# Router logits of the last three chunks computed straight into token-major layout, with a reordered TensorE prologue

A Trainium2 kernel in raw Bass, reviewed for correctness before it was run.

## The reference

~~~python
import numpy as np
import jax
import jax.numpy as jnp
def _softmax(x, axis=-1):
    return jax.nn.softmax(x, axis=axis)
def _gelu(x):
    return jax.nn.gelu(x, approximate=True)
def _silu(x):
    return jax.nn.silu(x)
def _sigmoid(x):
    return jax.nn.sigmoid(x)
def _layernorm(x, axis=-1, eps=1e-05):
    m = jnp.mean(x, axis=axis, keepdims=True)
    v = jnp.var(x, axis=axis, keepdims=True)
    return (x - m) / jnp.sqrt(v + eps)
def _scatter_add(tgt, idx, src, axis=0):
    return tgt.at[idx].add(src)
def _segment_sum(src, seg, n):
    return jax.ops.segment_sum(src, seg, n)
kernel_name = 'mk_recurrent_d2_jaxref_r8_615867'
def setup_inputs(seed: int=0):
    np.random.seed(seed)
    _w = jnp.asarray
    def _L0_attn_setup():
        import jax, jax.numpy as jnp
        import numpy as np
        B, T, D, S = (4, 512, 256, 256)
        EPS = 1e-05
        def _rmsnorm(x, w, eps):
            var = jnp.mean(jnp.square(x), axis=-1, keepdims=True)
            return x * jax.lax.rsqrt(var + eps) * w
        def _linear_scan(f, z):
            def step(h, fz):
                f_t, z_t = fz
                h = f_t * h + z_t
                return (h, h)
            h0 = jnp.zeros((f.shape[0], f.shape[2]), dtype=f.dtype)
            fT = jnp.swapaxes(f, 0, 1)
            zT = jnp.swapaxes(z, 0, 1)
            _, hs = jax.lax.scan(step, h0, (fT, zT))
            return jnp.swapaxes(hs, 0, 1)
        key = jax.random.key(seed)
        ks = jax.random.split(key, 10)
        sd = 1.0 / np.sqrt(D)
        ss = 1.0 / np.sqrt(S)
        return {'x': jax.random.normal(ks[0], (B, T, D), dtype=jnp.float32), 'rms_w': jnp.ones((D,), dtype=jnp.float32), 'Wf_w': jax.random.uniform(ks[1], (S, D), minval=-sd, maxval=sd, dtype=jnp.float32), 'Wf_b': jax.random.uniform(ks[2], (S,), minval=-sd, maxval=sd, dtype=jnp.float32), 'Wzg_w': jax.random.uniform(ks[3], (S, D), minval=-sd, maxval=sd, dtype=jnp.float32), 'Wz_w': jax.random.uniform(ks[4], (S, D), minval=-sd, maxval=sd, dtype=jnp.float32), 'Wga_w': jax.random.uniform(ks[5], (S, D), minval=-sd, maxval=sd, dtype=jnp.float32), 'Wgb_w': jax.random.uniform(ks[6], (S, D), minval=-sd, maxval=sd, dtype=jnp.float32), 'Wout_w': jax.random.uniform(ks[7], (D, S), minval=-ss, maxval=ss, dtype=jnp.float32), 'Wout_b': jax.random.uniform(ks[8], (D,), minval=-ss, maxval=ss, dtype=jnp.float32)}
    _L0_attn_in = _L0_attn_setup()
    def _L0_ffn_setup():
        import jax, jax.numpy as jnp
        import numpy as np
        D_MODEL = 256
        D_FF = 1024
        N_EXPERTS = 4
        B, S = (2, 256)
        key = jax.random.key(seed)
        ks = jax.random.split(key, 6)
        scale = 0.02
        return {'hidden_states': jax.random.normal(ks[0], (B, S, D_MODEL), dtype=jnp.float32), 'Wr': jax.random.normal(ks[1], (D_MODEL, N_EXPERTS), dtype=jnp.float32) * scale, 'br': jnp.zeros((N_EXPERTS,), dtype=jnp.float32), 'Wg': jax.random.normal(ks[2], (N_EXPERTS, D_MODEL, D_FF), dtype=jnp.float32) * scale, 'Wu': jax.random.normal(ks[3], (N_EXPERTS, D_MODEL, D_FF), dtype=jnp.float32) * scale, 'Wd': jax.random.normal(ks[4], (N_EXPERTS, D_FF, D_MODEL), dtype=jnp.float32) * scale}
    _L0_ffn_in = _L0_ffn_setup()
    def _L1_attn_setup():
        import jax, jax.numpy as jnp
        import numpy as np
        BATCH, L = (2, 128)
        D_MODEL, D_INNER, D_STATE, DT_RANK, K = (256, 512, 16, 128, 4)
        def _reference_tuple_inner(hidden_states, W_in, conv_w, conv_b, W_x, W_dt, b_dt, A_log, D, W_out, b_out):
            b, l, _ = hidden_states.shape
            xz = jnp.einsum('bld,ed->bel', hidden_states, W_in)
            x, z = jnp.split(xz, 2, axis=1)
            conv_state = x[:, :, -K:]
            xc = jax.lax.conv_general_dilated(x, conv_w[:, None, :], window_strides=(1,), padding=[(K - 1, 0)], feature_group_count=D_INNER, dimension_numbers=('NCH', 'OIH', 'NCH'))
            xc = jax.nn.silu(xc + conv_b[None, :, None])
            x_dbl = jnp.einsum('bdl,ed->ble', xc, W_x)
            dt, Bm, Cm = jnp.split(x_dbl, [DT_RANK, DT_RANK + D_STATE], axis=-1)
            dt = jnp.einsum('blr,dr->bdl', dt, W_dt)
            delta = jax.nn.softplus(dt + b_dt[None, :, None])
            A = -jnp.exp(A_log)
            def step(state, inp):
                d_t, b_t, c_t, u_t = inp
                dA = jnp.exp(d_t[..., None] * A)
                state = dA * state + (d_t * u_t)[..., None] * b_t[:, None, :]
                y_t = jnp.einsum('bdn,bn->bd', state, c_t)
                return (state, y_t)
            xs = (delta.transpose(2, 0, 1), Bm.transpose(1, 0, 2), Cm.transpose(1, 0, 2), xc.transpose(2, 0, 1))
            init = jnp.zeros((b, D_INNER, D_STATE), delta.dtype)
            last_state, ys = jax.lax.scan(step, init, xs)
            y = ys.transpose(1, 2, 0) + D[None, :, None] * xc
            y = y * jax.nn.silu(z)
            out = jnp.einsum('bdl,ed->ble', y, W_out) + b_out
            return (out, conv_state, last_state)
        key = jax.random.key(seed)
        ks = jax.random.split(key, 9)
        g = lambda i, shape, s: jax.random.normal(ks[i], shape, jnp.float32) * s
        A_log = jnp.log(jnp.broadcast_to(jnp.arange(1, D_STATE + 1, dtype=jnp.float32), (D_INNER, D_STATE)))
        return {'hidden_states': g(0, (BATCH, L, D_MODEL), 1.0), 'W_in': g(1, (2 * D_INNER, D_MODEL), 0.02), 'conv_w': g(2, (D_INNER, K), 0.2), 'conv_b': g(3, (D_INNER,), 0.02), 'W_x': g(4, (DT_RANK + 2 * D_STATE, D_INNER), 0.02), 'W_dt': g(5, (D_INNER, DT_RANK), 0.02), 'b_dt': g(6, (D_INNER,), 0.02), 'A_log': A_log, 'D': jnp.ones((D_INNER,), jnp.float32), 'W_out': g(7, (D_MODEL, D_INNER), 0.02), 'b_out': g(8, (D_MODEL,), 0.02)}
    _L1_attn_in = _L1_attn_setup()
    def _L1_ffn_setup():
        import jax, jax.numpy as jnp
        import numpy as np
        def binarize_weight(w):
            alpha = jnp.mean(jnp.abs(w), axis=tuple(range(1, w.ndim)), keepdims=True)
            bw = jnp.where(w >= 0, 1.0, -1.0) * alpha
            return jax.lax.stop_gradient(bw - w) + w
        key = jax.random.key(seed)
        k1, k2, k3 = jax.random.split(key, 3)
        in_features, out_features = (256, 256)
        x = jax.random.normal(k1, (8, 256, in_features), dtype=jnp.float32)
        std = np.sqrt(2.0 / out_features).astype(np.float32)
        weight = jax.random.normal(k2, (out_features, in_features), dtype=jnp.float32) * std
        bias = jax.random.normal(k3, (out_features,), dtype=jnp.float32) * 0.01
        return {'x': x, 'weight': weight, 'bias': bias}
    _L1_ffn_in = _L1_ffn_setup()
    _d = {'L0_attn_x': _L0_attn_in['x'], 'L0_attn_rms_w': _L0_attn_in['rms_w'], 'L0_attn_Wf_w': _L0_attn_in['Wf_w'], 'L0_attn_Wf_b': _L0_attn_in['Wf_b'], 'L0_attn_Wzg_w': _L0_attn_in['Wzg_w'], 'L0_attn_Wz_w': _L0_attn_in['Wz_w'], 'L0_attn_Wga_w': _L0_attn_in['Wga_w'], 'L0_attn_Wgb_w': _L0_attn_in['Wgb_w'], 'L0_attn_Wout_w': _L0_attn_in['Wout_w'], 'L0_attn_Wout_b': _L0_attn_in['Wout_b'], 'L0_ffn_Wr': _L0_ffn_in['Wr'], 'L0_ffn_br': _L0_ffn_in['br'], 'L0_ffn_Wg': _L0_ffn_in['Wg'], 'L0_ffn_Wu': _L0_ffn_in['Wu'], 'L0_ffn_Wd': _L0_ffn_in['Wd'], 'L1_attn_W_in': _L1_attn_in['W_in'], 'L1_attn_conv_w': _L1_attn_in['conv_w'], 'L1_attn_conv_b': _L1_attn_in['conv_b'], 'L1_attn_W_x': _L1_attn_in['W_x'], 'L1_attn_W_dt': _L1_attn_in['W_dt'], 'L1_attn_b_dt': _L1_attn_in['b_dt'], 'L1_attn_A_log': _L1_attn_in['A_log'], 'L1_attn_D': _L1_attn_in['D'], 'L1_attn_W_out': _L1_attn_in['W_out'], 'L1_attn_b_out': _L1_attn_in['b_out'], 'L1_ffn_weight': _L1_ffn_in['weight'], 'L1_ffn_bias': _L1_ffn_in['bias']}
    _x0 = _d['L0_attn_x']
    _d['L0_attn_x'] = jax.random.normal(jax.random.fold_in(jax.random.key(seed), 1), (2, 2048, 256), dtype=_x0.dtype)
    del _x0
    return _d
def reference(L0_attn_x, L0_attn_rms_w, L0_attn_Wf_w, L0_attn_Wf_b, L0_attn_Wzg_w, L0_attn_Wz_w, L0_attn_Wga_w, L0_attn_Wgb_w, L0_attn_Wout_w, L0_attn_Wout_b, L0_ffn_Wr, L0_ffn_br, L0_ffn_Wg, L0_ffn_Wu, L0_ffn_Wd, L1_attn_W_in, L1_attn_conv_w, L1_attn_conv_b, L1_attn_W_x, L1_attn_W_dt, L1_attn_b_dt, L1_attn_A_log, L1_attn_D, L1_attn_W_out, L1_attn_b_out, L1_ffn_weight, L1_ffn_bias):
    def _L0_attn_ref(x, rms_w, Wf_w, Wf_b, Wzg_w, Wz_w, Wga_w, Wgb_w, Wout_w, Wout_b):
        import jax, jax.numpy as jnp
        import numpy as np
        B, T, D, S = (4, 512, 256, 256)
        EPS = 1e-05
        def _rmsnorm(x, w, eps):
            var = jnp.mean(jnp.square(x), axis=-1, keepdims=True)
            return x * jax.lax.rsqrt(var + eps) * w
        def _linear_scan(f, z):
            def step(h, fz):
                f_t, z_t = fz
                h = f_t * h + z_t
                return (h, h)
            h0 = jnp.zeros((f.shape[0], f.shape[2]), dtype=f.dtype)
            fT = jnp.swapaxes(f, 0, 1)
            zT = jnp.swapaxes(z, 0, 1)
            _, hs = jax.lax.scan(step, h0, (fT, zT))
            return jnp.swapaxes(hs, 0, 1)
        residual = x
        xn = _rmsnorm(x, rms_w, EPS)
        ga = jnp.einsum('btd,sd->bts', xn, Wga_w)
        gb = jnp.einsum('btd,sd->bts', xn, Wgb_w)
        out_gate = jax.nn.silu(ga) * gb
        f = jax.nn.sigmoid(jnp.einsum('btd,sd->bts', xn, Wf_w) + Wf_b)
        z = jnp.einsum('btd,sd->bts', xn, Wz_w) * jax.nn.sigmoid(jnp.einsum('btd,sd->bts', xn, Wzg_w))
        h = _linear_scan(f.astype(jnp.bfloat16), z.astype(jnp.bfloat16))
        gated = (out_gate.astype(jnp.bfloat16) * h).astype(jnp.float32)
        y = jnp.einsum('bts,ds->btd', gated, Wout_w) + Wout_b
        return y + residual
    def _L0_ffn_ref(hidden_states, Wr, br, Wg, Wu, Wd):
        import jax, jax.numpy as jnp
        import numpy as np
        D_MODEL = 256
        D_FF = 1024
        N_EXPERTS = 4
        B, S = (2, 256)
        b, s, d = hidden_states.shape
        x = hidden_states.reshape(-1, d)
        logits = x @ Wr + br
        probs = jax.nn.softmax(logits, axis=-1)
        top_w, top_idx = jax.lax.top_k(probs, 1)
        g = jnp.einsum('td,edf->tef', x, Wg)
        u = jnp.einsum('td,edf->tef', x, Wu)
        h = jax.nn.silu(g) * u
        y = jnp.einsum('tef,efd->ted', h, Wd)
        sel = jnp.take_along_axis(y, top_idx[:, :, None], axis=1)[:, 0]
        out = sel * top_w
        return out.reshape(b, s, d)
    def _L1_attn_ref(hidden_states, W_in, conv_w, conv_b, W_x, W_dt, b_dt, A_log, D, W_out, b_out):
        import jax, jax.numpy as jnp
        import numpy as np
        BATCH, L = (2, 128)
        D_MODEL, D_INNER, D_STATE, DT_RANK, K = (256, 512, 16, 128, 4)
        def _reference_tuple_inner(hidden_states, W_in, conv_w, conv_b, W_x, W_dt, b_dt, A_log, D, W_out, b_out):
            b, l, _ = hidden_states.shape
            xz = jnp.einsum('bld,ed->bel', hidden_states, W_in)
            x, z = jnp.split(xz, 2, axis=1)
            conv_state = x[:, :, -K:]
            xc = jax.lax.conv_general_dilated(x, conv_w[:, None, :], window_strides=(1,), padding=[(K - 1, 0)], feature_group_count=D_INNER, dimension_numbers=('NCH', 'OIH', 'NCH'))
            xc = jax.nn.silu(xc + conv_b[None, :, None])
            x_dbl = jnp.einsum('bdl,ed->ble', xc, W_x)
            dt, Bm, Cm = jnp.split(x_dbl, [DT_RANK, DT_RANK + D_STATE], axis=-1)
            dt = jnp.einsum('blr,dr->bdl', dt, W_dt)
            delta = jax.nn.softplus(dt + b_dt[None, :, None])
            A = -jnp.exp(A_log)
            def step(state, inp):
                d_t, b_t, c_t, u_t = inp
                dA = jnp.exp(d_t[..., None] * A)
                state = dA * state + (d_t * u_t)[..., None] * b_t[:, None, :]
                y_t = jnp.einsum('bdn,bn->bd', state, c_t)
                return (state, y_t)
            xs = (delta.transpose(2, 0, 1), Bm.transpose(1, 0, 2), Cm.transpose(1, 0, 2), xc.transpose(2, 0, 1))
            init = jnp.zeros((b, D_INNER, D_STATE), delta.dtype)
            last_state, ys = jax.lax.scan(step, init, xs)
            y = ys.transpose(1, 2, 0) + D[None, :, None] * xc
            y = y * jax.nn.silu(z)
            out = jnp.einsum('bdl,ed->ble', y, W_out) + b_out
            return (out, conv_state, last_state)
        return _reference_tuple_inner(hidden_states, W_in, conv_w, conv_b, W_x, W_dt, b_dt, A_log, D, W_out, b_out)[0]
    def _L1_ffn_ref(x, weight, bias):
        import jax, jax.numpy as jnp
        import numpy as np
        def binarize_weight(w):
            alpha = jnp.mean(jnp.abs(w), axis=tuple(range(1, w.ndim)), keepdims=True)
            bw = jnp.where(w >= 0, 1.0, -1.0) * alpha
            return jax.lax.stop_gradient(bw - w) + w
        bw = binarize_weight(weight)
        return jnp.einsum('bsi,oi->bso', x, bw) + bias
    x = L0_attn_x
    xn = _layernorm(x, axis=-1)
    s = _L0_attn_ref(xn, L0_attn_rms_w, L0_attn_Wf_w, L0_attn_Wf_b, L0_attn_Wzg_w, L0_attn_Wz_w, L0_attn_Wga_w, L0_attn_Wgb_w, L0_attn_Wout_w, L0_attn_Wout_b)
    g = _silu(_L0_ffn_ref(xn, L0_ffn_Wr, L0_ffn_br, L0_ffn_Wg, L0_ffn_Wu, L0_ffn_Wd))
    x = x + s * g
    xn = _layernorm(x, axis=-1)
    s = _L1_attn_ref(xn, L1_attn_W_in, L1_attn_conv_w, L1_attn_conv_b, L1_attn_W_x, L1_attn_W_dt, L1_attn_b_dt, L1_attn_A_log, L1_attn_D, L1_attn_W_out, L1_attn_b_out)
    g = _silu(_L1_ffn_ref(xn, L1_ffn_weight, L1_ffn_bias))
    x = x + s * g
    return x
_drawn_inputs = setup_inputs
def setup_inputs(seed=0):
    import zlib
    import numpy as np
    out = dict(_drawn_inputs(seed))
    spreads = {'L0_attn_rms_w': (1.0, 0.2), 'L0_ffn_br': (0.0, 0.1), 'L1_attn_D': (1.0, 0.2)}
    factors = {}
    for name, (base, spread) in spreads.items():
        noise = np.random.default_rng([zlib.crc32(name.encode()), seed]).standard_normal(out[name].shape)
        drawn = base * np.exp(spread * noise) if base else spread * noise
        out[name] = jnp.asarray(drawn.astype(out[name].dtype))
    for name, factor in factors.items():
        out[name] = (out[name] * factor).astype(out[name].dtype)
    return out
~~~

## The kernel before

This version passed the check below.

Parts that the change does not touch are left out, as marked.

~~~python
from contextlib import ExitStack
import concourse.bass as bass
from concourse import mybir
P = 128
B, T, D = 2, 2048, 256
KB = D // P
TILES = B * T // P
TPC = 4
CH = TPC * P
CPB = T // CH
CHUNKS = B * CPB
TPB = T // P
S0 = 256
SB = S0 // P
NE, FF = 4, 1024
FB = FF // P
HALF = FF // 2
SLOTS = TILES + NE - 1
ROWS = SLOTS + 1
FILL = 3
WIDE = D + 2
TOKENS = B * T
XG_BUFS = 8
BW_TILE = 3
POST_BUFS = 4
DI, DS, DR, KC = 512, 16, 128, 4
DB = DI // P
XR = DR + 2 * DS
EPS = 1e-5
PARTS = 3
B_MIX, B_GATE, B_OUT = range(3)
# ... lines 32 to 36 left out
ALU = mybir.AluOpType
ACT = mybir.ActivationFunctionType
AX_X = mybir.AxisListType.X
PROJ_F, PROJ_ZG, PROJ_Z, PROJ_GA, PROJ_GB = range(5)
UNITS = DS * DB
STATE_BUFS = 4
DBU_BUFS = 3
DA_BUFS = 8
X_STEPS = DB + 2
SOFT_STEPS = 2 * DB
AHEAD = 4
POOL_SPREADS = (4, 7, 10, 11)
SPREAD_LEAD = 4
PE_X = (0, 1, 2, 3, 7, 8, 9, 10)
PE_G = (13, 14, 16, 18)
PE_DT = (21, 23, 24, 26)
PE_DL = (28, 33, 37, 41)
PE_BC = (29, 30, 31, 32)
PE_BT = 47
PE_DUT = (49, 50, 53, 54)
PE_Z = (50, 52, 53, 56, 57, 58, 60, 61)
PE_XN = (60, 62)
PE_YF = (20, 32, 35, 37)
PE_OUT = (39, 40, 43, 44, 46, 47, 48, 49)
PE_SKIP = (9, 10, 11, 12)
ACT_X = (5, 6, 12, 18)
ACT_SILU = 24
ACT_SOFT = (33, 38, 43, 44)
ACT_DUT = (52, 53, 56, 57)
ACT_YF = (30, 35, 40, 41)
DVE_CONV = (3, 4, 5, 6, 7, 8, 9, 11, 12, 13, 14, 15)
DVE_GATE = (8, 9, 10, 11)
DVE_DT = 27
DVE_DELTA = (31, 36, 41, 44)
DVE_BC = 33
DVE_BT = 48
DVE_Z = (53, 58, 59, 62)
DVE_RESULT = (45, 50)
DVE_XN = (61, 63)
POOL_DU = (7, 9, 10, 11)
POOL_RES = (9, 11)
SUM_AT = {(13, 0): 0, (13, 1): 3, (13, 2): 3, (13, 3): 3, (14, 0): 4, (14, 1): 4, (14, 2): 5, (14, 3): 5, (15, 0): 7,
          (15, 1): 7, (15, 2): 8, (15, 3): 8, (0, 0): 13, (0, 1): 13, (0, 2): 14, (0, 3): 14, (1, 0): 14, (1, 1): 15,
          (1, 2): 16, (1, 3): 17}
BANK_OF = {"X0": 0, "X1": 1, "X2": 0, "X3": 1, "G0": 0, "G1": 1, "DT": 0, "DL0": 0, "DL1": 0, "DL2": 0, "DL3": 0,
           "BT": 0, "DUT0": 0, "DUT1": 0, "DUT2": 0, "DUT3": 0, "XN0": 0, "XN1": 0, "YF0": 1, "YF1": 0, "YF2": 1,
           "YF3": 1, "BC": 1, "OUT0": 1, "OUT1": 1, "Z0": 1, "Z1": 1, "Z2": 0, "Z3": 1}
LAST_SPREADS = (4, 7, 10, 11)
LAST_PE_YF = (20, 32, 36, 37)
LAST_PE_OUT = (38, 40, 43, 44, 46, 47, 48, 49)
LAST_ACT_YF = (26, 35, 39, 41)
LAST_RESULT = (45, 50)
LAST_SUMS = {0: (14, 15, 16, 16), 1: (17, 18, 19, 19), 12: (57, 58, 59, 60), 13: (61, 62, 63, 63)}
SUMS_AT = [[] for _ in range(UNITS)]
for n in (*range(DS - 3, DS), *range(DS - 3)):
    for d in range(DB):
        back = n >= DS - 3
        at = SUM_AT[n, d] if (n, d) in SUM_AT else DB * (n + 3) + d
        SUMS_AT[at].append((int(back), n, d))
SUMS_LAST = [[entry for entry in SUMS_AT[u] if entry[0] or entry[1] not in LAST_SUMS] for u in range(UNITS)]
for n, at in LAST_SUMS.items():
    for d in range(DB):
        SUMS_LAST[at[d]].append((0, n, d))
CLAIMED = {"DT": PE_DT[0], "BC": PE_BC[0], "BT": PE_BT}
for h in range(2):
    CLAIMED[f"G{h}"], CLAIMED[f"OUT{h}"], CLAIMED[f"XN{h}"] = PE_G[2 * h], PE_OUT[TPC * h], PE_XN[h]
for d in range(DB):
    CLAIMED[f"X{d}"], CLAIMED[f"Z{d}"], CLAIMED[f"DL{d}"] = PE_X[KB * d], PE_Z[KB * d], PE_DL[d]
    CLAIMED[f"DUT{d}"], CLAIMED[f"YF{d}"] = PE_DUT[d], PE_YF[d]
JOBS = ("X0", "X1", "X2", "X3", "G0", "G1", "DT", "DL0", "DL1", "DL2", "DL3", "YF0", "YF1", "YF2", "YF3", "BC", "OUT0",
        "OUT1", "BT", "DUT0", "DUT1", "DUT2", "DUT3", "Z0", "Z1", "Z2", "Z3", "XN0", "XN1")
CLAIMS = sorted(JOBS, key=lambda name: CLAIMED[name])
FIRST_CLAIMS = {"X0": 0, "X1": 1, "X2": 2, "X3": 3, "Z0": 6, "Z1": 7, "Z2": 4, "Z3": 5, "DT": 0, "DL0": 1, "DL1": 2,
                "DL2": 3, "DL3": 0, "XN0": 6, "XN1": 7, "BC": 6, "BT": 7, "DUT0": 1, "DUT1": 2, "DUT2": 3, "DUT3": 0}
FIRST_PIECES = 2
LAST_TURNED = (6, 7, 4, 5)
WARM = 10
IDLE_PRODUCTS = 12
FIRST_TURN, BANK_A, BANK_B = -2, 6, 7
def claims_of(turn):
    if turn < 0:
        return tuple(FIRST_CLAIMS) if turn == -1 else ("XN0", "XN1")
    needs = {"G": turn < CHUNKS, "Y": 1 <= turn < CHUNKS, "O": 1 <= turn < CHUNKS, "XN": turn < CHUNKS - 2}
    return [name for name in CLAIMS if needs.get(name.rstrip("0123"), needs.get(name[0], turn < CHUNKS - 1))]
def pool_spreads(q):
    return POOL_SPREADS if q + 1 < CHUNKS else LAST_SPREADS
PLACE = {}
count = [0] * 8
for turn in range(FIRST_TURN, CHUNKS + 1):
    for name in claims_of(turn):
        number = FIRST_CLAIMS[name] if turn < 0 else (BANK_A, BANK_B)[BANK_OF[name]]
        PLACE[turn, name] = number, count[number]
        count[number] += 1
def build(nc, a, out):
    with ExitStack() as ctx:
        def sem(name):
            return ctx.enter_context(nc.semaphore(name))
        def sb(stack, name, shape, dt=F32):
            return stack.enter_context(nc.sbuf_tensor(name, shape, dt))
        sorted_x = nc.dram_tensor("sorted_x", (ROWS * P, WIDE), F32).ap()
        c_rows = nc.dram_tensor("c_rows", (CHUNKS, DS, CH), F32).ap()
        x_mix = nc.dram_tensor("x_mix", (TOKENS, 2 * D), F32).ap()
        x1_xn = nc.dram_tensor("x1_xn", (TOKENS, 2 * D), F32).ap()
        x_mix_t = x_mix.rearrange("(p t) d -> p t d", p=P)
        x1_xn_t = x1_xn.rearrange("(p t) d -> p t d", p=P)
        ident = sb(ctx, "ident", [P, P])
        one = sb(ctx, "one", [P, 1])
        w_in = sb(ctx, "w_in", [P, KB, 2 * DI])
        w_x = sb(ctx, "w_x", [P, DB, XR])
        w_dt = sb(ctx, "w_dt", [P, DI])
        w_out = sb(ctx, "w_out", [P, DB, D])
        bwT = sb(ctx, "bwT", [P, KB, D])
        bias_b = sb(ctx, "bias_b", [P, 3, 2, D], BF16)
        ones_b = sb(ctx, "ones_b", [P, P], BF16)
        cols1 = sb(ctx, "cols1", [P, DB, KC + 3])
        negA = sb(ctx, "negA", [P, DB, DS])
        dest_u = sb(ctx, "dest_u", [P, TILES], U32)
        top_w = sb(ctx, "top_w", [P, TILES])
        idx4 = sb(ctx, "idx4", [P, TPC], U32)
        neg_half = sb(ctx, "neg_half", [P, TILES])
        l0 = ExitStack()
        x_sb = sb(l0, "x_sb", [P, TILES, D])
        w_gu = [sb(l0, f"w_gu{i}", [P, 2, KB, FF]) for i in range(2)]
        w_d = sb(l0, "w_d", [P, NE * FB * D])
        w0 = sb(l0, "w0", [P, 5, KB, S0])
        wo_f = sb(l0, "wo_f", [P, SB, D])
        wo_b = sb(l0, "wo_b", [P, 3, SB, D], BF16)
        bias_f = sb(l0, "bias_f", [PARTS, 3 * D + PARTS])
        cols0 = sb(l0, "cols0", [P, 2, 2])
        w_r = sb(l0, "w_r", [P, KB, NE])
        small = sb(l0, "small", [P, 2 * NE + 2 * TILES + SLOTS + 1])
        st0 = sb(l0, "st0", [P, TILES, 6])
        mean0 = sb(l0, "mean0", [P, TILES])
        var0 = sb(l0, "var0", [P, TILES])
        tmp0 = sb(l0, "tmp0", [P, 4, TILES])
        rstd0 = sb(l0, "rstd0", [P, TILES])
        rr0 = sb(l0, "rr0", [P, TILES])
        rt = sb(l0, "rt", [P, 8, TILES, NE])
# ... lines 175 to 179 left out
        xr_st = sb(l0, "xr_st", [P, TPC, D])
        xT = sb(l0, "xT", [P, CHUNKS * KB * CH])
        f_sb = sb(l0, "f_sb", [P, SB, CH], BF16)
        z_sb = sb(l0, "z_sb", [P, SB, CH], BF16)
# ... lines 184 to 209 left out
        hidT = [t.rearrange("p (f t) -> p f t", t=P) for t in
                (xT[:, 0:KB * CH], sg_a[:].rearrange("p s c -> p (s c)"))]
        bw_w, bw_t = gated[:].bitcast(F32), wo_f
        bw_a = sb(l0, "bw_a", [P, KB])
# ... lines 214 to 239 left out
        bank = [ctx.enter_context(nc.psum_tensor(f"bank{i}", [P, 512], F32)) for i in range(8)]
# ... lines 241 to 260 left out
        logits_copied = sem("logits_copied")
        logits_ready = sem("logits_ready")
        shifted = sem("shifted")
        exp_ready = sem("exp_ready")
# ... lines 265 to 270 left out
        xr_turned = sem("xr_turned")
        xrT_ready = sem("xrT_ready")
        proj_ready = sem("proj_ready")
        sig_ready = sem("sig_ready")
# ... lines 275 to 366 left out
        def _(sp):
            for c in range(CHUNKS):
                sp.dma_start(x_sb[:, c * TPC:(c + 1) * TPC, :],
                             a["x"][:, c * TPC:(c + 1) * TPC, :]).then_inc(ld_x[c], 16)
                if c == 1:
                    for t, name in ((ident, "ident"), (w_r, "w_r")):
                        sp.dma_start(t[:], a[name]).then_inc(ld_first, 16)
            for t, name in ((cols0, "cols0"), (tri, "tri"), (small, "small"), (bias_f, "bias_f")):
# ... lines 375 to 443 left out
            for half in range(2):
                lo = half * TPC // 2
                rows = slice(tiles_of(0).start + lo, tiles_of(0).start + lo + TPC // 2)
                sp.dma_start(x_ld[:, lo:lo + TPC // 2, :], x1_xn_t[:, rows, D:2 * D]).then_inc(xn2_first[half], 16)
            load_xn(1)
            store_c(0)
# ... lines 450 to 532 left out
                if 1 <= j <= SLOTS:
                    rstd(j - 1)
                if j >= 2 and j != SLOTS:
                    scatter(j - 2)
            pool.sem_inc(layer0_done, 1)
            pool.wait_ge(layer0_done, 5)
            def make_du(t, d):
                pool.wait_ge(xc_ready, DB * (t + 1) + (DB if t >= 0 else d + 1))
                wait_freed(pool, t, f"DL{d}")
                pool.tensor_tensor(du[:, d, :], delta[(t + 1) % B][:, d, :], xc[:, d, :], ALU.mult).then_inc(du_ready, 1)
            def residual(q, h):
                o_st = g_out[q % B][:, 2 * h:2 * h + 2, :]
                wait_freed(pool, q + 1, f"OUT{h}")
                pool.wait_ge(x1_in, 16 * q + 16)
                pool.tensor_tensor(o_st, o_st, x1[:, 2 * h:2 * h + 2, :], ALU.add).then_inc(out_ready, 1)
            def spread_du(q, n):
                wait_past(pool, dbu_full, unit(q, DB * (n - DBU_BUFS) + DB))
                wait_freed(pool, q - 1, "DUT3")
                if q == 0:
                    wait_freed(pool, -1, "BT")
                at = DS * q + n
                pool.tensor_tensor(dbuT[at % DBU_BUFS][:], duT[q % B][:],
                                   bT[q % B][:, :, n:n + 1].broadcast_to([P, TPC, DI]), ALU.mult).then_inc(dbuT_pool, 1)
            for d in range(DB - 1):
                make_du(-1, d)
            for q in range(CHUNKS):
                for n in range(DS):
                    g = DS * q + n
                    h = hst[n % STATE_BUFS]
                    if g == CHUNKS * DS - 1:
                        break
                    pool.wait_ge(scan_done, unit(q, DB * n + DB))
                    if q < CHUNKS - B:
                        pool.tensor_copy(carry1[q % B][:, n, :], h[:, :, CH - 1]).then_inc(carry_done, 1)
                    pool.wait_ge(c_loaded[n // 2 % 2], 64 * q + 16 * (n // 4 + 1))
                    if q < CHUNKS - B:
                        pool.wait_ge(carry_done, g + 1)
                    c = c_bc[:, n % STATE_BUFS, :].unsqueeze(1).broadcast_to([P, DB, CH])
                    pool.tensor_tensor(h[:], h[:], c, ALU.mult).then_inc(hc_ready, 1)
                    for d in range(DB):
                        if q + 1 < CHUNKS and POOL_DU[d] == n:
                            make_du(q, d)
                    if n + SPREAD_LEAD in pool_spreads(q):
                        spread_du(q, n + SPREAD_LEAD)
                    if 1 <= q < CHUNKS - 1 and n in POOL_RES:
                        residual(q - 1, POOL_RES.index(n))
        @block.scalar
        def _(act):
            def turn_inputs(c, u):
                for k in range(KB):
                    at = (c * KB + k) * CH
                    act.wait_ge(xr_turned, KB * c + k + 1)
                    act.copy(xT[:, at:at + CH], bank[2 * u + k][:]).then_inc(xrT_ready, 1)
            def copy_logits(c, u):
                act.wait_ge(logits_made, c + 1)
                wait_past(act, logits_ready, c - 1)
                act.copy(logitsT[:, u, :], bank[4 + u][0:NE, :]).then_inc(logits_copied, 1)
            turn_inputs(0, 0)
            for c in range(1, CHUNKS):
                turn_inputs(c, c % 2)
                copy_logits(c - 1, (c - 1) % 2)
                if c == CHUNKS // 2 + 1:
                    act.wait_ge(ld_w0, 32)
                    act.wait_ge(ld_small, 16 * 4)
                    for k in range(KB):
                        act.activation(w0[:, :, k, :], w0[:, :, k, :], ACT.Copy,
                                       scale=cols0[:, k, 0:1]).then_inc(w0_scaled, 1)
            copy_logits(CHUNKS - 1, (CHUNKS - 1) % 2)
            def mixer(c):
                for s in range(SB):
                    r = 10 * c + 5 * s
                    act.wait_ge(proj_ready, r + PROJ_F + 1)
                    wait_past(act, gated_ready, SB * c)
                    act.activation(f_sb[:, s, :], bank[2 + PROJ_F][:], ACT.Sigmoid,
                                   bias=cols0[:, s, 1:2]).then_inc(sig_ready, 1)
                    act.wait_ge(proj_ready, r + PROJ_ZG + 1)
                    act.activation(sg_z[:, s, :], bank[2 + PROJ_ZG][:], ACT.Sigmoid).then_inc(sig_ready, 1)
                    act.wait_ge(proj_ready, r + PROJ_GA + 1)
                    act.activation(sg_a[:, s, :], bank[2 + PROJ_GA][:], ACT.Sigmoid).then_inc(sig_ready, 1)
            act.wait_ge(shifted, 1)
            act.activation(rt[:, 2], rt[:, 1], ACT.Exp).then_inc(exp_ready, 1)
            act.wait_ge(zero_filled, 16 * (ROWS // FILL))
            act.wait_ge(split_ready, 1)
            mixer(0)
            with act.Fori(1, CHUNKS) as c:
                mixer(c)
            def turn_in(j):
                if j == 0:
                    act.wait_ge(gated_ready, SB * (CHUNKS - 1) + 1)
                act.wait_ge(xg_turned, j + 1)
                act.copy(xgT, bank[0][:, 0:D]).then_inc(xgT_ready, 1)
            def gate(j, half):
                act.wait_ge(up_ready, 2 * j + half + 1)
                act.activation(silu_g[:, half, :], bank[1 + 2 * half][:], ACT.Silu).then_inc(silu_ready, 1)
            act.wait_ge(ld_w1, 16 * 6)
            act.activation(negA[:], negA[:], ACT.Exp).then_inc(a_pre, 1)
            act.wait_ge(a_pre, 1)
            act.mul(negA[:], negA[:], -1.0).then_inc(a_pre, 1)
            def silu_out(j):
                act.wait_ge(down_ready, j + 1)
                if j >= 2:
                    act.wait_ge(x1_made, j - 1)
                act.activation(ye[:, j % 2, :], bank[7][:, 0:D], ACT.Silu,
                               scale=xg[:, j % XG_BUFS, D:D + 1]).then_inc(ye_ready, 1)
            turn_in(0)
            gate(0, 0)
            gate(0, 1)
            turn_in(1)
            for j in range(1, SLOTS):
                gate(j, 0)
                if j == BW_TILE:
                    act.wait_ge(bw_turned, 1)
                    act.copy(bwT[:], bank[7][:].rearrange("p (k o) -> p k o", k=KB)).then_inc(bwT_ready, 1)
                gate(j, 1)
                if j + 1 < SLOTS:
                    turn_in(j + 1)
                silu_out(j - 1)
            silu_out(SLOTS - 1)
            act.wait_ge(a_pre, 2)
            act.wait_ge(bwT_ready, 1)
            act.sem_inc(layer0_done, 1)
            act.wait_ge(layer0_done, 5)
            def x_half(t, d):
                step = X_STEPS * (t + 1) + d
                b = (t + 1) % B
                wait_full(act, t, f"X{d}")
                if d == 0:
                    act.copy(xpad[:, :, 0:KC - 1], halo[b][:]).then_inc(x_padded, 1)
# ... lines 661 to 791 left out
        def _(v):
# ... lines 793 to 861 left out
            ids = small[:, 2 * NE + TILES + SLOTS + 1:]
            logits, shift, ex, eq, oh, tot, cum = (rt[:, k] for k in range(7))
            v.wait_ge(ld_small, 16 * 4)
            v.wait_ge(logits_ready, CHUNKS)
            then(v.tensor_tensor(logits, bank[7][:, 0:TILES * NE].rearrange("p (t e) -> p t e", e=NE),
                                 per_tile(rms), ALU.mult))
            then(v.tensor_tensor(logits, logits, per_expert(br), ALU.add))
            then(v.tensor_reduce(rs[:, 0, :], logits, AX_X, ALU.max))
            v.tensor_tensor(shift, logits, per_tile(rs[:, 0, :]), ALU.subtract).then_inc(shifted, 1)
            then(v.tensor_tensor(eq, logits, per_tile(rs[:, 0, :]), ALU.is_equal))
            then(v.tensor_tensor(eq, eq, per_expert(prio), ALU.mult))
            then(v.tensor_reduce(rs[:, 1, :], eq, AX_X, ALU.max))
# ... lines 874 to 905 left out
            def mixer(c, b):
                k = [0]
                def chain(ins):
                    k[0] += 1
                    ins.then_inc(v_l0, 1)
                    return c * L0_STEPS + k[0]
                def rows():
                    wait_past(v, scattered, 64 * c)
                    wait_past(v, mix_added, 2 * c)
# ... lines 915 to 922 left out
                if early is None:
                    rows()
                for s in range(SB):
                    r = 10 * c + 5 * s
                    if early == 0 and s == 1:
                        place_rows()
                    if early == 1 and s == 1:
                        rows()
                    v.wait_ge(proj_ready, r + PROJ_Z + 1)
                    v.wait_ge(sig_ready, 6 * c + 3 * s + 2)
# ... lines 933 to 948 left out
                if early == 0:
                    rows()
                    v.wait_ge(st_ready, 1)
                for h in range(2):
# ... lines 953 to 1064 left out
            def turn_b(t):
                wait_full(v, t, "BT")
                rows = place(t, "BT")[:].rearrange("p (t n) -> p t n", n=P)
                if t == CHUNKS - 2:
                    v.tensor_copy(c_last[:], rows[:, :, P - 1]).then_inc(c_turned, 1)
                is_freed(v.tensor_copy(bT[(t + 1) % B][:], rows[:, :, P - 2 * DS:P - DS]), t, "BT")
            def result(t, h):
                g = g_out[(t - 1) % B][:, 2 * h:2 * h + 2, :]
# ... lines 1073 to 1104 left out
            def first_relu(d, step):
                M = place(-1, f"DL{d}")
# ... lines 1107 to 1141 left out
                    n, d = divmod(u, DB)
                    h, at = hst[n % STATE_BUFS], unit(q, u)
                    v.wait_ge(dbu_full, at + 1)
                    v.wait_ge(dA_ready, at + 1)
                    wait_past(v, y_added, at - STATE_BUFS * DB + 1)
                    v.tensor_tensor_scan(h[:, d, :], dA[:, at % DA_BUFS, :], bank[4 + u % 2][:],
                                         carry1[q % B][:, n, d:d + 1], ALU.mult, ALU.add).then_inc(scan_done, 1)
                    slot(q, u)
            def sum_tile(i):
                z, h = zy[(CHUNKS - 1) % B][:, i, :], bank[LAST_TURNED[i]]
                v.wait_ge(h_scaled, i + 1)
                v.wait_ge(y_tile, i + 1)
                v.tensor_tensor(h[:], bank[i][:], zy[(CHUNKS - 2) % B][:, i, :], ALU.add).then_inc(y_summed, 1)
                v.wait_ge(y_summed, i + 1)
                v.tensor_tensor(z, h[:], z, ALU.mult).then_inc(y_gated, 1)
            def residual(h):
                o_st = g_out[(CHUNKS - 2) % B][:, 2 * h:2 * h + 2, :]
                wait_freed(v, CHUNKS - 1, f"OUT{h}")
                v.wait_ge(x1_in, 16 * (CHUNKS - 1))
                v.tensor_tensor(o_st, o_st, x1[:, 2 * h:2 * h + 2, :], ALU.add).then_inc(res_last, 1)
            def tile_result(i):
                g = g_out[(CHUNKS - 1) % B][:, i, :]
                v.wait_ge(tile_out, i + 1)
                v.tensor_tensor(g, bank[LAST_TURNED[i]][:, 0:D], g, ALU.mult).then_inc(tile_gated, 1)
                v.wait_ge(tile_gated, i + 1)
                v.tensor_tensor(g, g, x_ld[:, i, :], ALU.add).then_inc(tile_done, 1)
            v.wait_ge(z_ready, CHUNKS)
            v.wait_ge(hc_ready, CHUNKS * DS - 1)
            for i in range(TPC):
                sum_tile(i)
            residual(0)
            wait_freed(v, CHUNKS - 1, "G1")
            v.wait_ge(x1_last, 16)
            tile_result(0)
            residual(1)
            for i in range(1, TPC):
                tile_result(i)
        @block.tensor
        def _(pe):
            pe.wait_ge(ld_x[0], 16)
            for i in range(WARM):
                pe.wait_ge(tile_stats, min(i + 1, 2 * TPC))
                pe.matmul(bank[7][:, 0:D], x_sb[:, 0, 0:P], x_sb[:, 0, :], start=True, stop=True)
            pe.wait_ge(ld_first, 32)
            def turn_inputs(c, u):
                pe.wait_ge(xr_ready, TPC * c + TPC)
                wait_past(pe, xrT_ready, KB * (c - 1))
                for k in range(KB):
                    for i in range(TPC):
                        ins = pe.transpose(bank[2 * u + k][:, i * P:(i + 1) * P],
                                           scaled_st[u][:, i, k * P:(k + 1) * P], ident[:])
                    ins.then_inc(xr_turned, 1)
            def logits(c, u):
                pe.wait_ge(xrT_ready, KB * c + KB)
                wait_past(pe, logits_copied, c - 1)
                for k in range(KB):
                    at = (c * KB + k) * CH
                    ins = pe.matmul(bank[4 + u][0:NE, :], w_r[:, k, :], xT[:, at:at + CH], start=(k == 0),
                                    stop=(k == KB - 1))
                ins.then_inc(logits_made, 1)
            def turn_logits(c, u):
                pe.wait_ge(logits_copied, c + 1)
                for i in range(TPC):
                    at = (c * TPC + i) * NE
                    ins = pe.transpose(bank[7][:, at:at + NE], logitsT[:, u, i * P:(i + 1) * P], ident[0:NE, 0:NE])
                ins.then_inc(logits_ready, 1)
            for c in range(0, CHUNKS, 2):
                turn_inputs(c, 0)
                turn_inputs(c + 1, 1)
                for u in range(2):
                    if c > 0:
                        turn_logits(c - 2 + u, u)
                    logits(c + u, u)
            turn_logits(CHUNKS - 2, 0)
            def ranks():
                pe.wait_ge(onehot_ready, 1)
                pe.wait_ge(set_done, 4)
                n = TILES * NE
                oh = rt[:, 4].rearrange("p t e -> p (t e)")
                pe.matmul(bank[7][:, n:2 * n], tri[:], oh, start=True, stop=True)
                pe.matmul(bank[7][:, 2 * n:3 * n], ones[:], oh, start=True, stop=True).then_inc(ranks_ready, 1)
            def turn_in(j):
                pe.wait_ge(xg_loaded[j % XG_BUFS], 16 * (j // XG_BUFS + 1))
                for k in range(KB):
                    ins = pe.transpose(bank[0][:, k * P:(k + 1) * P], xg[:, j % XG_BUFS, k * P:(k + 1) * P], ident[:])
                ins.then_inc(xg_turned, 1)
            def project(c, s, w):
                if s > 0 and w == PROJ_F:
                    pe.wait_ge(sig_ready, 6 * c + 1)
                if s > 0 and w == PROJ_ZG:
                    pe.wait_ge(sig_ready, 6 * c + 2)
                if s > 0 and w == PROJ_Z:
                    pe.wait_ge(v_l0, L0_STEPS * c + 5)
                if s == 0 and w == PROJ_F:
                    wait_past(pe, sig_ready, 6 * c - 2)
                if s == 0 and w == PROJ_GB:
                    wait_past(pe, mix_added, 2 * c)
                for k in range(KB):
                    ins = pe.matmul(bank[2 + w][:], w0[:, w, k, s * P:(s + 1) * P],
                                    xT[:, bass.ds((c * KB + k) * CH, CH)], start=(k == 0), stop=(k == KB - 1))
                ins.then_inc(proj_ready, 1)
            def mixer(c, ahead):
                for s in range(SB):
                    for w in range(5):
                        if s == 0 and w == PROJ_F:
                            continue
                        if isinstance(c, int) and c == 0 and s == 0 and w == PROJ_GA:
                            ranks()
                        project(c, s, w)
                if ahead:
                    project(c + 1, 0, PROJ_F)
                else:
                    turn_in(0)
                if isinstance(c, int) and c == 0:
                    pe.wait_ge(split_ready, 1)
                    pe.wait_ge(bias_ready, 2)
                pe.wait_ge(gated_ready, SB * c + SB)
                for h in range(2):
                    if h == 0:
                        wait_past(pe, mix_added, 2 * c - 1)
                    pe.matmul(bank[7 - h][:], ones_b[:], bias_b[:, B_MIX].rearrange("p h d -> p (h d)"), start=True,
                              stop=False)
                    for i in range(2):
                        o = bank[7 - h][:, i * D:(i + 1) * D]
                        t = (2 * h + i) * P
                        for s in range(SB):
                            for part in range(3):
                                ins = pe.matmul(o, gated[:, s, t:t + P], wo_b[:, part, s, :], start=False,
                                                stop=(i == 1 and s == SB - 1 and part == 2))
                    ins.then_inc(mix_ready, 1)
            pe.wait_ge(w0_scaled, KB)
            project(0, 0, PROJ_F)
            turn_logits(CHUNKS - 1, (CHUNKS - 1) % 2)
            mixer(0, True)
            with pe.Fori(1, CHUNKS - 1) as c:
                mixer(c, True)
            mixer(CHUNKS - 1, False)
            pe.wait_ge(ld_moe, 16)
            pe.wait_ge(eid_ready, 1)
            def up(j, half):
                if half == 0:
                    pe.wait_ge(xgT_ready, j + 1)
                    pe.wait_ge(gu_loaded[j % 2], 16 * (j // 2 + 1))
                wait_past(pe, hid_ready, 2 * (j - 1) + half + 1 if j else 0)
                for n in range(2):
                    for i in range(FB // 2):
                        at = half * HALF + i * P
                        for k in range(KB):
                            ins = pe.matmul(bank[1 + 2 * half + n][:, i * P:(i + 1) * P],
                                            w_gu[j % 2][:, n, k, at:at + P], xgT[:, k, :], start=(k == 0),
                                            stop=(k == KB - 1))
                ins.then_inc(up_ready, 1)
            def down(j, e):
                pe.wait_ge(hid_ready, 2 * j + 2)
                if j == 0:
                    pe.wait_ge(mix_added, 2 * CHUNKS)
                if j == BW_TILE - 1:
                    pe.wait_ge(bwT_ready, 1)
                wait_past(pe, ye_ready, j)
                for i in range(FB):
                    ins = pe.matmul(bank[7][:, 0:D], hidT[j % 2][:, i, :], w_d[:, bass.ds(e * (FB * D) + i * D, D)],
                                    start=(i == 0), stop=(i == FB - 1))
                ins.then_inc(down_ready, 1)
            def expert(j):
                return pe.value_load(eid[0:1, bass.ds(j, 1)], min_val=0, max_val=NE - 1)
            def turn_bw():
                pe.wait_ge(bw_ready, 1)
                pe.wait_ge(ye_ready, BW_TILE - 1)
                for k in range(KB):
                    for o in range(KB):
                        ins = pe.transpose(bank[7][:, k * D + o * P:k * D + (o + 1) * P],
                                           bw_t[:, o, k * P:(k + 1) * P], ident[:])
                ins.then_inc(bw_turned, 1)
            e = expert(0)
            up(0, 0)
            up(0, 1)
            turn_in(1)
            for j in range(1, SLOTS):
                before, e = e, expert(j)
                up(j, 0)
                if j == BW_TILE:
                    turn_bw()
                up(j, 1)
                if j + 1 < SLOTS:
                    turn_in(j + 1)
                down(j - 1, before)
            down(SLOTS - 1, e)
            pe.sem_inc(layer0_done, 1)
            for i in range(IDLE_PRODUCTS):
                pe.matmul(bank[0][:], w_in[:, 0, 0:P], w_in[:, 0, 0:CH], start=True, stop=True)
            pe.wait_ge(layer0_done, 5)
            def claim(turn, name):
                number, at = PLACE[turn, name]
                wait_past(pe, freed[number], at)
                return bank[number]
            def turn_xn2(t, k):
                pe.wait_ge(xn2_in, 16 * (t + 2))
                M = claim(t, f"XN{k}")
# ... lines 1340 to 1342 left out
            def x_half(t, d, k):
                if d == 0 and k == 0:
                    wait_freed(pe, t - 1, "XN1")
                M = claim(t, f"X{d}") if k == 0 else place(t, f"X{d}")
# ... lines 1347 to 1350 left out
            def z_part(t, i, k):
                M = claim(t, f"Z{i}") if k == 0 else place(t, f"Z{i}")
# ... lines 1353 to 1356 left out
            def gate_half(t, h, i):
                M = claim(t, f"G{h}") if i == 0 else place(t, f"G{h}")
# ... lines 1359 to 1366 left out
            def turn_y(t, d):
                if d == 0:
                    pe.wait_ge(y_gated, TPC * t)
                M = claim(t, f"YF{d}")
# ... lines 1371 to 1373 left out
            def low_rank(t, name, lo, n, d):
# ... lines 1375 to 1378 left out
                M = claim(t, name) if d == 0 else place(t, name)
# ... lines 1380 to 1382 left out
            def dt(t, d):
                if d == 0:
                    wait_freed(pe, t, "DT")
                M = claim(t, f"DL{d}")
                is_full(pe.matmul(M[:], w_dt[:, d * P:(d + 1) * P], dt_sb[:], start=True, stop=True), t, f"DL{d}")
            def turn_b(t):
                wait_freed(pe, t, "BC")
                M = claim(t, "BT")
# ... lines 1391 to 1393 left out
            def turn_du(t, d):
# ... lines 1395 to 1398 left out
                M = claim(t, f"DUT{d}")
# ... lines 1400 to 1402 left out
            def out_proj(t, h, part):
# ... lines 1404 to 1406 left out
                M = claim(t, f"OUT{h}") if part == 0 else place(t, f"OUT{h}")
# ... lines 1408 to 1469 left out
            for half in range(2):
                pe.wait_ge(xn2_first[half], 16)
                for k in range(KB):
                    M = claim(-2, f"XN{k}") if half == 0 else place(-2, f"XN{k}")
# ... lines 1474 to 1566 left out
def kernel(L0_attn_x, L0_attn_rms_w, L0_attn_Wf_w, L0_attn_Wf_b, L0_attn_Wzg_w, L0_attn_Wz_w, L0_attn_Wga_w,
# ... lines 1568 to 1572 left out
    from concourse.bass_utils import run_bass_kernel_spmd
    def rows(w):
        w = np.asarray(w)
        return np.swapaxes(w.reshape(w.shape[0] // P, P, *w.shape[1:]), 0, 1)
    def spread(r):
        r = np.asarray(r)
        return np.broadcast_to(r, (P, *r.shape))
    wt = [rows(np.asarray(w).T) for w in (L0_attn_Wf_w, L0_attn_Wzg_w, L0_attn_Wz_w, L0_attn_Wga_w, L0_attn_Wgb_w)]
    w_gu = np.stack([np.stack([rows(np.asarray(w)[e]) for w in (L0_ffn_Wg, L0_ffn_Wu)], 1) for e in range(NE)], 1)
    consts = np.concatenate([np.arange(NE, 0, -1), P * np.arange(TILES), np.arange(SLOTS + 1)]).astype(np.float32)
    ids = (np.arange(P)[:, None] * TILES + np.arange(TILES)).astype(np.float32)
    arrays = {
        "x": rows(np.asarray(L0_attn_x).reshape(B * T, D)),
        "cols0": np.stack([rows(L0_attn_rms_w), rows(L0_attn_Wf_b)], 2),
        "w_r": rows(L0_ffn_Wr),
        "tri": np.triu(np.ones((P, P), np.float32), 1),
        "small": np.concatenate([spread(L0_ffn_br), spread(consts), ids], 1),
# ... lines 1590 to 1592 left out
        "w0": np.stack(wt, 1),
        "wo": rows(np.asarray(L0_attn_Wout_w).T),
        "w_gu": w_gu.reshape(P, -1),
        "w_d": np.stack([rows(np.asarray(L0_ffn_Wd)[e]) for e in range(NE)], 1).reshape(P, -1),
        "w_in": rows(np.asarray(L1_attn_W_in).T),
        "w_x": rows(np.asarray(L1_attn_W_x).T),
        "w_dt": np.asarray(L1_attn_W_dt).T,
        "w_out": rows(np.asarray(L1_attn_W_out).T),
        "cols1": np.concatenate([rows(L1_attn_conv_w)] + [rows(c)[:, :, None] for c in
                                (L1_attn_conv_b, L1_attn_b_dt, L1_attn_D)], 2),
        "a_log": rows(L1_attn_A_log),
        "bw_w": rows(L1_ffn_weight),
    }
    nc = bacc.Bacc("TRN2", target_bir_lowering=False, num_devices=1)
    ins, aps = {}, {}
    for name, x in arrays.items():
        x = np.ascontiguousarray(x)
        ins[f"in_{name}"] = x
        aps[name] = nc.dram_tensor(f"in_{name}", x.shape, mybir.dt.from_np(x.dtype), kind="ExternalInput").ap()
    out = nc.dram_tensor("out_0", (P, TILES, D), F32, kind="ExternalOutput").ap()
# ... lines 1613 to 1617 left out
~~~

## The change

The router logits of each chunk were made as an expert-major product, copied to SBUF by ScalarE and turned back by TensorE. From chunk `DIRECT` = 5 on, the turned inputs `xT` become the stationary operand, so that one pair of matmuls per tile leaves token-major logits in `bank[7]` directly. This removes three ScalarE copies and three rounds of transposes from the end of the router phase. The last turned inputs and the last logits are placed around `project(0, 0, PROJ_F)` so that TensorE has work while ScalarE finishes its copies.

~~~diff
--- before.py
+++ after.py
@@ -110,8 +110,9 @@
                 "DL2": 3, "DL3": 0, "XN0": 6, "XN1": 7, "BC": 6, "BT": 7, "DUT0": 1, "DUT1": 2, "DUT2": 3, "DUT3": 0}
 FIRST_PIECES = 2
 LAST_TURNED = (6, 7, 4, 5)
 WARM = 10
+DIRECT = 5
 IDLE_PRODUCTS = 12
 FIRST_TURN, BANK_A, BANK_B = -2, 6, 7
 def claims_of(turn):
     if turn < 0:
@@ -589,16 +590,16 @@
                 act.copy(logitsT[:, u, :], bank[4 + u][0:NE, :]).then_inc(logits_copied, 1)
             turn_inputs(0, 0)
             for c in range(1, CHUNKS):
                 turn_inputs(c, c % 2)
-                copy_logits(c - 1, (c - 1) % 2)
+                if c - 1 < DIRECT:
+                    copy_logits(c - 1, (c - 1) % 2)
                 if c == CHUNKS // 2 + 1:
                     act.wait_ge(ld_w0, 32)
                     act.wait_ge(ld_small, 16 * 4)
                     for k in range(KB):
                         act.activation(w0[:, :, k, :], w0[:, :, k, :], ACT.Copy,
                                        scale=cols0[:, k, 0:1]).then_inc(w0_scaled, 1)
-            copy_logits(CHUNKS - 1, (CHUNKS - 1) % 2)
             def mixer(c):
                 for s in range(SB):
                     r = 10 * c + 5 * s
                     act.wait_ge(proj_ready, r + PROJ_F + 1)
@@ -1198,22 +1199,36 @@
                     at = (c * KB + k) * CH
                     ins = pe.matmul(bank[4 + u][0:NE, :], w_r[:, k, :], xT[:, at:at + CH], start=(k == 0),
                                     stop=(k == KB - 1))
                 ins.then_inc(logits_made, 1)
+            def direct_logits(c):
+                pe.wait_ge(xrT_ready, KB * c + KB)
+                for i in range(TPC):
+                    at = (c * TPC + i) * NE
+                    for k in range(KB):
+                        rows = (c * KB + k) * CH + i * P
+                        ins = pe.matmul(bank[7][:, at:at + NE], xT[:, rows:rows + P], w_r[:, k, :], start=(k == 0),
+                                        stop=(k == KB - 1))
+                ins.then_inc(logits_ready, 1)
             def turn_logits(c, u):
                 pe.wait_ge(logits_copied, c + 1)
                 for i in range(TPC):
                     at = (c * TPC + i) * NE
                     ins = pe.transpose(bank[7][:, at:at + NE], logitsT[:, u, i * P:(i + 1) * P], ident[0:NE, 0:NE])
                 ins.then_inc(logits_ready, 1)
-            for c in range(0, CHUNKS, 2):
+            for c in range(0, DIRECT + 1, 2):
                 turn_inputs(c, 0)
                 turn_inputs(c + 1, 1)
                 for u in range(2):
                     if c > 0:
                         turn_logits(c - 2 + u, u)
-                    logits(c + u, u)
-            turn_logits(CHUNKS - 2, 0)
+                    if c + u < DIRECT:
+                        logits(c + u, u)
+            direct_logits(DIRECT)
+            turn_inputs(CHUNKS - 2, 0)
+            turn_inputs(CHUNKS - 1, 1)
+            turn_logits(DIRECT - 1, (DIRECT - 1) % 2)
+            direct_logits(CHUNKS - 2)
             def ranks():
                 pe.wait_ge(onehot_ready, 1)
                 pe.wait_ge(set_done, 4)
                 n = TILES * NE
@@ -1270,9 +1285,9 @@
                                                 stop=(i == 1 and s == SB - 1 and part == 2))
                     ins.then_inc(mix_ready, 1)
             pe.wait_ge(w0_scaled, KB)
             project(0, 0, PROJ_F)
-            turn_logits(CHUNKS - 1, (CHUNKS - 1) % 2)
+            direct_logits(CHUNKS - 1)
             mixer(0, True)
             with pe.Fori(1, CHUNKS - 1) as c:
                 mixer(c, True)
             mixer(CHUNKS - 1, False)
~~~

## The check

The check is the build for the chip, then a run in the instruction-level simulator with its race detector on. The run must end, and the outputs must be finite and agree with the reference within bounds. The ways it can end:

A. it passes
B. a data race: two accesses to the same memory (SBUF, PSUM or DRAM) that nothing orders, a PSUM bank conflict among them
C. a semaphore race: a wait that different increments can meet, or an increment or clear that is not ordered with a wait and can change what the wait sees
D. deadlock or hang: instructions wait on each other for ever, whether the build finds the cycle, the simulator stops, or the run times out
E. NaN or inf turns up in an output or on the way
F. wrong values: finite, but they differ from the reference by more than the check allows
G. a read of memory that was never written or still holds another tile's data, or an access out of bounds
H. the build refuses the kernel: no space, an operand or instruction that the hardware rules do not allow, or a check of the builder such as low-precision accumulation
I. the chip stops the program with an error

## The review, before the run

**New TensorE order.** The loop runs c = 0, 2, 4. Then come `direct_logits(5)`, `turn_inputs(6, 0)`, `turn_inputs(7, 1)`, `turn_logits(4, 0)` and `direct_logits(6)`. After these come the `w0_scaled` wait, `project(0, 0, PROJ_F)` and `direct_logits(7)`.

**Counts, safe.**
- `logits_ready` gets five increments from turns and three from direct products. That is 8, which meets `v.wait_ge(logits_ready, CHUNKS)`. All come from TensorE.
- `copy_logits(4)` waits for `logits_ready` >= 3. The first three increments are turns 0, 1 and 2, so `logitsT[:, 0]` is free. The swapped order of 5 before 4 comes later and misleads no visible wait.
- `logits_made` and `logits_copied` now end at 5. The largest visible waits on them are both 5.

**Deadlock, none found.** `direct_logits(5)` needs `xrT_ready` >= 12. ScalarE reaches that after `copy_logits(3)`, whose product was made in trip c = 2. `copy_logits(4)` needs `logits(4, 0)`, which is issued before `direct_logits(5)`. The input turns of chunks 6 and 7 need `xrT_ready` 10 and 12, both already reachable.

**Layout and numerics, safe.** `xT[:, rows:rows + P]` as stationary and `w_r[:, k, :]` as moving give [tokens, NE], the layout the transpose produced. The start `(c * KB + k) * CH + i * P` selects tile i of chunk c. Contraction is still over D in two fp32 steps.

**Bank 7, safe.** Each four-column group runs start then stop before the next begins. The Trainium skill's PSUM page says that a first matmul clears written-bits and leaves data alone, so finished neighbours keep their values. VectorE reads only after the eighth increment.

**Banks 4 and 5, safe.** The last copies are chunk 4 from bank 4 and chunk 3 from bank 5. `turn_logits(4, 0)` waits for `logits_copied` >= 5 before the mixer reuses either.

**Banks 2 and 3, the least trusted place.** `turn_inputs(7, 1)` writes `bank[2 * u + k]`, which is banks 2 and 3. ScalarE empties them with `act.copy(xT[:, at:at + CH], bank[2 * u + k][:])`, raising `xrT_ready` to 15 and then 16. `project(0, 0, PROJ_F)` writes `bank[2 + w]` with w = 0, which is all of bank 2. It must therefore follow `xrT_ready` = 15.

TensorE's waits before that write are:
- `direct_logits(6)` waits for `xrT_ready` >= 2·6 + 2 = 14, which covers chunk 6 only.
- `turn_logits(4, 0)` waits for `logits_copied` >= 5, signalled in ScalarE's trip c = 5.
- `pe.wait_ge(w0_scaled, KB)` is also met in ScalarE's trip c = 5, before `turn_inputs(6, 0)` and `turn_inputs(7, 1)` on that engine.
- `wait_past(pe, sig_ready, 6 * c - 2)` has target -2 for c = 0, so it orders nothing.
- `xr_ready` concerns the scaled inputs and does not follow ScalarE's chunk 7 copy.

The old code was covered twice. `logits(7, 1)` waited for `xrT_ready` >= 16 before the projection. `turn_logits(6, 0)` waited for `logits_copied` >= 7, and that copy followed the chunk 7 copies on ScalarE. The change removes both. The wait for 16 now sits in `direct_logits(7)`, one line after the projection.

So ScalarE's read of bank 2 and TensorE's overwrite of it are unordered. The small products between them may usually give ScalarE time, but that is timing and not a semaphore. The PSUM page warns that TensorE writing a bank and quadrant while ScalarE reads it is a collision. A late copy would also put projection values into `xT`. Bank 3 is safe, because `PROJ_ZG` comes after the wait for 16. Placing `direct_logits(CHUNKS - 1)`, or its wait, before `project(0, 0, PROJ_F)` would close the gap.

A: 7%, B: 86%, C: 2%, D: 2%, E: 0.5%, F: 1%, G: 0.5%, H: 0.5%, I: 0.5%.

Forecast: B

## The result

The version failed with a data race.

~~~text
PsumBankConflict: PSUM bank conflict (core 0): PE WRITE(bank2) and the earlier Activation READ(bank2) both use PSUM bank 2, partitions 0-31, and nothing orders them: the earlier instruction is Activation instruction #22 and engine PE is only synchronized with Activation instructions through #21. Two engines may not access one 2048-byte PSUM bank within the same 32-partition quadrant at the same time, reads included and whether or not their bytes overlap (here partitions 0-127 on Activation and 0-127 on PE): the bank is one single-ported RAM per partition and the hardware does not arbitrate. On trn2 the NEFF runs to completion and NRT reports TRAINIUM_NC_ERROR_TYPE_PSUM_COLLISION (NRT_EXEC_COMPLETED_WITH_ERR, code 1004), a colliding read can return corrupted data and a colliding Activation or DVE write is mostly dropped; measured for every pairing of a PE write, an Activation read or write and a DVE read or write in one block, clean across quadrants and across banks. Order the two with a semaphore wait, or put them on different banks. (neuron-cc's scheduler fences such pairs, in a pass concourse does not run; Tile serializes the accesses to each PSUM bank.)
Prior Instruction I-2266 : ACT TensorCopy wait:S[xr_turned]>=15 out=[dt.float32@xT_set+7168:[[8192, 128], [1, 512]]] in=[dt.float32@bank2_set:[[512, 128], [1, 512]]]  update:S[xrT_ready]++1
Current Instruction I-9010 :  PE Matmult wait:S[w0_scaled]>=2 out=[dt.float32@bank2_set:[[512, 128], [1, 512]]] in=[dt.float32@xT_set:[[8192, 128], [1, 512]], dt.float32@w0_set:[[2560, 128], [1, 128]]] start_tensor_calc=True stop_tensor_calc=False tile_size=(128, 128) tile_position=(0, 0) 
~~~

## The repair

A later version passed the same check. Against the failing version:

~~~diff
--- before.py
+++ after.py
@@ -1278,18 +1278,19 @@
                               stop=False)
                     for i in range(2):
                         o = bank[7 - h][:, i * D:(i + 1) * D]
                         t = (2 * h + i) * P
                         for s in range(SB):
                             for part in range(3):
                                 ins = pe.matmul(o, gated[:, s, t:t + P], wo_b[:, part, s, :], start=False,
                                                 stop=(i == 1 and s == SB - 1 and part == 2))
                     ins.then_inc(mix_ready, 1)
+            pe.wait_ge(xrT_ready, KB * CHUNKS)
             pe.wait_ge(w0_scaled, KB)
             project(0, 0, PROJ_F)
             direct_logits(CHUNKS - 1)
             mixer(0, True)
             with pe.Fori(1, CHUNKS - 1) as c:
                 mixer(c, True)
             mixer(CHUNKS - 1, False)
             pe.wait_ge(ld_moe, 16)
             pe.wait_ge(eid_ready, 1)
~~~

## Why

**The two instructions.** The tool names an Activation copy out of bank 2 and a TensorE write to bank 2. The copy waits on `S[xr_turned]>=15` and writes `xT_set+7168`. In ScalarE's `turn_inputs(c, u)` the offset is `at = (c * KB + k) * CH`, and 7168 = 14 · 512. That gives c = 7 and k = 0, and its wait `KB * c + k + 1` is 15. With u = 1 the source `bank[2 * u + k]` is bank 2. On completion it raises `xrT_ready` to 15.

The write waits on `S[w0_scaled]>=2`, starts at offset 0 of both `w0_set` and `xT_set`, and has start true and stop false. It is the first matmul of `project(0, 0, PROJ_F)`, whose output `bank[2 + w][:]` is bank 2 for w = 0.

**What orders them.** Nothing does. After the change TensorE runs `turn_inputs(CHUNKS - 1, 1)`, `turn_logits(DIRECT - 1, ...)`, `direct_logits(CHUNKS - 2)`, the wait on `w0_scaled`, and then the projection.
- `direct_logits(6)` waits for `xrT_ready` >= 2 · 6 + 2 = 14. The copy in question brings the value to 15.
- `turn_logits(4, 0)` waits for `logits_copied` >= 5, which ScalarE signals in trip c = 5.
- `w0_scaled` reaches 2 in that same trip, because `CHUNKS // 2 + 1` is 5.

**The tool's numbers.** Count the copies and activations of the scalar block from one.
- `turn_inputs(0, 0)` gives #1 and #2.
- Trips 1 to 4 give three each, up to #14.
- Trip 5 gives two input copies, one logits copy and two scalings, up to #19.
- Trip 6 gives #20 and #21, since `c - 1 < DIRECT` is now false.
- Trip 7 starts with #22.

So #21 is the copy that sets `xrT_ready` to 14, and #22 is the copy out of bank 2. This matches the message "only synchronized with Activation instructions through #21".

**Why the old version passed.** Its last loop trip ended with `logits(7, 1)`, which waits for `xrT_ready` >= 16. Its `turn_logits(CHUNKS - 2, 0)` waited for `logits_copied` >= 7, and that copy followed both chunk 7 input copies on ScalarE. Both stood before `project(0, 0, PROJ_F)`. The change removed the second and left the wait for 16 only in `direct_logits(CHUNKS - 1)`, one line after the projection.

**The repair.** One line is added: `pe.wait_ge(xrT_ready, KB * CHUNKS)`, which is 16, before the projection. `xrT_ready` is incremented by the copies themselves, so the projection cannot write bank 2 until #22 has completed. This is a cure and does not merely quiet the check.

It cannot block for ever. The copies that bring the value to 15 and 16 need `xr_turned` 15 and 16, and those come from `turn_inputs(CHUNKS - 1, 1)`, earlier in TensorE's program. The rest of the printed repair is unchanged context. A wait for 15 would be enough for bank 2, because bank 3 is first written by `PROJ_ZG` after `direct_logits(7)` has waited for 16 (not run). Moving `direct_logits(CHUNKS - 1)` in front of the projection should also close the gap (not run).

**Not settled.** The report says that no order exists. It does not say how often the two would overlap in time.

## On a chip

It can do harm on a chip whenever the copy and the matmul overlap: the Trainium skill's page "PSUM — Partial Sum Buffer" says that the hardware does not arbitrate, the run ends with status 1004, and a colliding read mostly returns wrong data. That would put bad values into the chunk 7 part of `xT`, which the router logits and the mixer read. How often the timing lets them overlap rests on nothing shown.

## The review in hindsight

The review was right on both the cause and the letter. The deciding step was to list the TensorE waits that could cover the projection and compare them with the value that the last reader of bank 2 produces: "`direct_logits(6)` waits for `xrT_ready` >= 2·6 + 2 = 14, which covers chunk 6 only", against the 15 that is needed. It also checked that the waits on `logits_copied` and `w0_scaled` are both met in ScalarE's trip c = 5, so neither could stand in for the missing one.

Comparing with the old code showed that two orderings had been removed together. The review separated bank 2 from bank 3 correctly, and the fix it proposed, moving the wait in front of `project(0, 0, PROJ_F)`, is in substance the line that the repair added.

## What to carry to other kernels

When a change removes or moves a step, list the waits that went with it and ask what else they were ordering, because a wait written for one buffer may also guard the next use of a bank. For each first write to a reused PSUM bank, find the last access on each other engine, compute the semaphore value which that access leaves, and check that a wait for at least that value, or a wait or barrier that implies that this access has completed, comes earlier in the writer's program. A wait one line too late does not hold back the write that stands before it, and on PSUM a read is enough to collide.
